# A change to a kernel

A Trainium2 kernel in raw Bass. Each change is traced through the code before it is run; then its result is given, and at the end why.

## The inputs

From the reference program:

~~~python
kernel_name = 'mk_macaron_d2_jaxref_r8_a08d59'
~~~

The reference program's inputs, by name, type and shape:

~~~text
L0_attn_x: float32 [8, 256, 256]
L0_attn_W_in: float32 [1024, 256]
L0_attn_conv_w: float32 [512, 4]
L0_attn_conv_b: float32 [512]
L0_attn_Wx: float32 [160, 512]
L0_attn_dt_ln_w: float32 [128]
L0_attn_b_ln_w: float32 [16]
L0_attn_c_ln_w: float32 [16]
L0_attn_Wdt: float32 [512, 128]
L0_attn_dt_bias: float32 [512]
L0_attn_A: float32 [512, 16]
L0_attn_D: float32 [512]
L0_attn_Wout: float32 [256, 512]
L0_ffn_gate_w: float32 [16, 256]
L0_ffn_w13: float32 [16, 352, 256]
L0_ffn_w2: float32 [16, 256, 176]
L0_ffn_sw13: float32 [704, 256]
L0_ffn_sw2: float32 [256, 352]
L1_attn_Wq: float32 [256, 256]
L1_attn_bq: float32 [256]
L1_attn_Wk: float32 [256, 256]
L1_attn_bk: float32 [256]
L1_attn_Wv: float32 [256, 256]
L1_attn_bv: float32 [256]
L1_attn_Wo: float32 [256, 256]
L1_attn_bo: float32 [256]
L1_ffn_SU_ug: float32 [256]
L1_ffn_SU_dp: float32 [1024]
L1_ffn_Wscale_ug: float32 [2048]
L1_ffn_Wscale_dp: float32 [256]
L1_ffn_W_up: float32 [1024, 256]
L1_ffn_W_gate: float32 [1024, 256]
L1_ffn_W_down: float32 [256, 1024]
~~~

## The kernel

This version passes the check below. Parts that the changes do not touch are left out, as marked.

~~~python
from contextlib import ExitStack
import numpy as np
import concourse.bass as bass
from concourse import mybir
F32 = mybir.dt.float32
F32R = mybir.dt.float32r
ALU = mybir.AluOpType
ACT = mybir.ActivationFunctionType
AX_X = mybir.AxisListType.X
P = 128
BATCH, SEQ, HID = 8, 256, 256
TOK = BATCH * SEQ
# ... lines 13 to 29 left out
class Sem:
    def __init__(self, k, name, per=0, credit=0, passes=0, total=0):
        self.per, self.key = per, k.kind + name
        key = self.key
        if key in k.used:
            self.sem, self.base = k.used[key]
        else:
            self.sem, self.base = k.ctx.enter_context(k.nc.semaphore(key)), credit
            if credit:
                k.credits.append(self)
        k.used[key] = self.sem, self.base + (total or passes * per)
    def at(self, count, it=0):
        v = it * self.per + (count + self.base)
        assert not isinstance(v, int) or v > 0, (self.key, count, it)
        return v
# ... lines 45 to 48 left out
        self.psum = ctx.enter_context(nc.psum_tensor("psum", [P, 8, 512], F32))
# ... lines 50 to 79 left out
    def at(self, name, shape, dt, off):
        return self.nc.alloc_sbuf_tensor_at(name, list(shape), dt, offset=off)
# ... lines 82 to 96 left out
    at = tile * P
# ... lines 98 to 114 left out
class Tail:
# ... lines 116 to 118 left out
        self.two = False
# ... lines 120 to 152 left out
        c, self.two = NCH - 1, True
# ... lines 154 to 170 left out
        self.two = False
    def bank(self, p=1):
# ... lines 173 to 242 left out
        for kb in range(KB):
# ... lines 244 to 271 left out
    def choose(self, e, c, bank, part=None):
# ... lines 273 to 282 left out
        if part in (None, 0):
            over = red.unsqueeze(2).broadcast_to([P, t, NEXP])
# ... lines 285 to 309 left out
        step(e.tensor_tensor(lg, lg, inv.unsqueeze(2).broadcast_to([P, t, NEXP]), ALU.mult))
# ... lines 311 to 412 left out
    def __init__(self, k, tag, sizes, pack, gates, before, tail, handed=False):
# ... lines 414 to 417 left out
        self.tiles, G = sum(sizes), max(sizes)
        self.G = G
        self.before, self.tail = before, tail
# ... lines 421 to 493 left out
    def first(self, e, tiles=None):
# ... lines 495 to 506 left out
        at, cols = i % self.PIECES, slice(c * CHUNK, (c + 1) * CHUNK)
# ... lines 508 to 754 left out
        t, ps = self.tail, self.k.psum
# ... lines 756 to 779 left out
        t, ps = self.tail, self.k.psum
# ... lines 781 to 851 left out
class Scan:
# ... lines 853 to 868 left out
    def __init__(self, k, tag, ins, before, tail, table):
        self.k, self.ins, self.before, self.tail, self.table = k, ins, before, tail, table
        k.kind = tag
        self.s_load, self.s_wh, self.s_wl = Sem(k, "load"), Sem(k, "wh"), Sem(k, "wl")
        self.s_one, self.s_zero, self.s_diag = Sem(k, "one"), Sem(k, "zero"), Sem(k, "diag")
# ... lines 874 to 910 left out
        at = a.off
# ... lines 912 to 916 left out
        self.hp = new("conv_in", [P, 2, 2, SEQ + KCONV - 1])
# ... lines 918 to 984 left out
    def early(self, e):
        e.wait_ge(self.s_load.sem, 16 * self.LOADS)
        w, step = self.raw.shape[1] // 4, self.PACE
        for n in range(4):
            if n % 2 == 0:
                e.wait_ge(self.prev.s_hL.sem, self.prev.s_hL.at(step + 1))
                step += 1
            e.tensor_copy(self.wH[:, n * w:(n + 1) * w], self.raw[:, n * w:(n + 1) * w]).then_inc(self.s_wh.sem, 1)
        e.wait_ge(self.s_wh.sem, self.s_wh.at(4))
        for n in range(4):
            if n % 2 == 0:
                e.wait_ge(self.prev.s_hL.sem, self.prev.s_hL.at(step + 1))
                step += 1
            e.tensor_tensor(self.wL[:, n * w:(n + 1) * w], self.raw[:, n * w:(n + 1) * w],
                            self.wH[:, n * w:(n + 1) * w].bitcast(F32), ALU.subtract).then_inc(self.s_wl.sem, 1)
        e.memset(self.mean[0][:], 1.0 / RANK).then_inc(self.s_one.sem, 1)
        e.memset(self.eps[:], EPS).then_inc(self.s_one.sem, 1)
        e.memset(self.hp[:, :, :, 0:KCONV - 1], 0.0).then_inc(self.s_one.sem, 1)
        for m in range(IB):
            e.wait_ge(self.prev.s_hL.sem, self.prev.s_hL.at(step + 1))
            step += 1
            for tap in range(KCONV):
                e.tensor_scalar(self.taps[:, m, tap, :], self.k.ident[:], self.cw[:, m, tap:tap + 1], None,
                                ALU.mult).then_inc(self.s_diag.sem, 1)
        for m in range(IB):
            e.tensor_scalar(self.Dd[:, m, :], self.k.ident[:], self.D[:, m:m + 1], None,
                            ALU.mult).then_inc(self.s_diag.sem, 1)
    def pool(self, e):
        def inputs(q):
# ... lines 1014 to 1021 left out
            e.tensor_tensor(self.st[q % self.NBUF][:], self.dtu[:, 2 * h:2 * h + 2, :],
                            self.Bs[:, q % self.RING, :].unsqueeze(1).broadcast_to([P, 2, CHUNK]),
# ... lines 1024 to 1115 left out
    def tensor(self, e):
        k, ps = self.k, self.k.psum
# ... lines 1118 to 1125 left out
        def conv(c, m, bank, part):
            e.wait_ge(self.s_hp.sem, self.s_hp.at(4 * c + m + 1))
            for tap in range(2 * part, 2 * part + 2):
                x = e.matmul(ps[:, bank, :].rearrange("p (s t) -> p s t", s=2), self.taps[:, m, tap, :],
                             self.hp[:, m % 2, :, tap:tap + SEQ], start=(tap == 0), stop=(tap == KCONV - 1))
# ... lines 1131 to 1179 left out
        def begin():
# ... lines 1181 to 1202 left out
            e.matmul(ps[:, self.BANK, :], self.pick[:, 0:1].broadcast_to([P, P]), self.bc[:, 0, :], start=True,
                     stop=True).then_inc(self.s_b0.sem, 1)
            e.wait_ge(self.s_relu.sem, self.s_relu.at(2))
        def spread(q):
# ... lines 1207 to 1210 left out
            e.matmul(ps[:, 6, :], self.pick[:, x:x + 1].broadcast_to([P, P]), self.bc[:, c % 2, :], start=True,
# ... lines 1212 to 1234 left out
        for i, bank in enumerate(self.ENDS):
# ... lines 1236 to 1238 left out
    def scalar(self, e):
        k, ps = self.k, self.k.psum
# ... lines 1241 to 1243 left out
        def first_tap(i):
            e.wait_ge(self.s_hp.sem, self.s_hp.at(i + 1))
            e.activation(self.u(0, i).rearrange("p (s t) -> p s t", s=2), self.hp[:, i % 2, :, 0:SEQ], ACT.Copy,
# ... lines 1247 to 1342 left out
        for it, bank in ((("h0", 0), 0), (("h1", 0), 1), (("v0", 0), None), (("h2", 0), 2), (("v1", 0), None),
                         (("h3", 0), 3), (("v2", 0), None), (("v3", 0), None)):
# ... lines 1345 to 1376 left out
    def vector(self, e):
        k, ps = self.k, self.k.psum
        def convolve(i):
# ... lines 1380 to 1382 left out
            for tap in range(1, KCONV):
                x, w = self.hp[:, i % 2, :, tap:tap + SEQ], self.cw[:, i, tap:tap + 1]
# ... lines 1385 to 1394 left out
        def weigh(q):
            st = self.st[q % self.NBUF]
            e.wait_ge(self.s_scan.sem, self.s_scan.at(q + 1))
            e.wait_ge(self.s_C.sem, self.s_C.at(q + 1))
            e.tensor_tensor(st[:], st[:], ps[:, 6, :].unsqueeze(1).broadcast_to([P, 2, CHUNK]), ALU.mult).then_inc(self.s_z.sem, 1)
        def gate(c, h):
            b, m = 2 * c + h, slice(2 * h, 2 * h + 2)
            e.wait_ge(self.s_y.sem, self.s_y.at(NST * (b + 1)))
            e.wait_ge(self.s_sg.sem, self.s_sg.at(4 * c + 2 * h + 2))
            if c:
                e.wait_ge(self.s_o.sem, self.s_o.at(4 * c))
            e.tensor_tensor(self.yg[:, m, :], ps[:, 4:6, :], self.sg[:, m, :], ALU.mult).then_inc(self.s_yg.sem, 1)
        def add(c, p, bank=self.BANK):
            e.wait_ge(self.s_o.sem, self.s_o.at(4 * c + 2 * p + 2))
            x = k.X[:, 4 * c + 2 * p:4 * c + 2 * p + 2, :].rearrange("p j f -> p (j f)")
            e.tensor_tensor(x, x, ps[:, bank, :], ALU.add).then_inc(self.tail.s_add.sem, 1)
        def low(c, p):
            self.tail.home = ps[:, self.BANK, :]
            self.tail.low(e, c, p)
            self.tail.home = None
        tail = self.before
        self.prev.freed(e)
        e.wait_ge(self.s_load.sem, 16 * self.LOADS)
        e.tensor_copy(self.pick[:], self.eye[:])
        for b in range(2):
            e.tensor_copy(self.bc[64:P, b, :], self.eye[64:P, 0:1].broadcast_to([64, CHUNK]))
        for i in range(IB):
            convolve(i)
        for p in range(2):
            tail.stats(e, NCH - 1, p)
        for p in range(2):
            tail.norm(e, NCH - 1, p)
        self.normed(e, 0, 0)
        tail.both(e, NCH - 1, 0)
        self.normed(e, 0, 1)
        e.memset(ps[:, 0:4, :].rearrange("p b (s t) -> p (b s) t", s=2)[:, :, 0], 0.0).then_inc(self.s_zero.sem, 1)
        e.wait_ge(self.s_nm.sem, self.s_nm.at(2))
        e.tensor_copy(self.bc[0:2 * NST, 0, :], self.wt[1][:]).then_inc(self.s_bH.sem, 1)
        self.rows_lo(e, 0)
        tail.both(e, NCH - 1, 1)
        self.first_steps(e)
        e.wait_ge(self.s_b0.sem, self.s_b0.at(1))
        e.wait_ge(self.s_dtu.sem, self.s_dtu.at(1))
        e.tensor_tensor(self.st[0][:], self.dtu[:, 0:2, :], ps[:, self.BANK, :].unsqueeze(1).broadcast_to([P, 2, CHUNK]),
                        ALU.mult).then_inc(self.s_m.sem, 1)
        for q in range(self.N):
            c, r = divmod(q, self.UNITS)
            scan(q)
            if c and r in (4, 12):
                add(c - 1, 0 if r == 4 else 1)
            if c == NCH - 1 and r in (14, 20):
                low(0, r // 20)
            weigh(q)
            if q and r % NST == 0:
                gate((q - 1) // self.UNITS, 0 if r else 1)
            if c == NCH - 1 and r in (5, 12):
                self.tail.stats(e, 0, int(r == 12))
        gate(NCH - 1, 1)
        for p in range(2):
            self.tail.stats(e, 1, p)
        for p in range(2):
            add(NCH - 1, p, self.ENDS[p])
        if not self.next:
            self.tail.final(self.tail.dve, e)
class Attention:
    UNITS = 8
    N = NCH * UNITS
    ROWS = 3 * HD + 2
    PAIRS = HEADS // 2
    JOBS = {(0, 1): ("v1", 0), (1, 1): ("q0", 1), (2, 0): ("ln0", -1), (2, 1): ("k0", 1), (3, 1): ("out1", -1),
            (4, 1): ("q1", 1), (5, 1): ("k1", 1), (6, 0): ("ln1", -1), (6, 1): ("v0", 1), (7, 1): ("out0", 0)}
    BANK = 7
    def __init__(self, k, tag, ins, before, tail, rows, fixed):
        self.k, self.ins, self.before, self.tail = k, ins, before, tail
        self.rows, self.fixed = rows, fixed
        k.kind = tag
        self.s_load, self.s_wh, self.s_wl = Sem(k, "load"), Sem(k, "wh"), Sem(k, "wl")
        self.s_fix, self.s_kept, self.s_fill = Sem(k, "fix"), Sem(k, "kept"), Sem(k, "fill")
        self.s_one, self.s_bo = Sem(k, "one"), Sem(k, "bo")
        self.s_in, self.s_hi, self.s_lo = Sem(k, "in"), Sem(k, "hi"), Sem(k, "lo")
# ... lines 1475 to 1481 stand in the diff
        self.s_vp, self.s_v = Sem(k, "vp"), Sem(k, "v")
        self.s_oH, self.s_oL, self.s_out = Sem(k, "oH"), Sem(k, "oL"), Sem(k, "out")
        self.prior, last = {}, ("v1", 0)
        for c in range(NCH):
            for u in range(self.UNITS):
                for slot in range(2):
                    job = self.job(c, u, slot)
                    if job:
                        self.prior[job], last = last, job
        self.prior["out1", NCH - 1] = last
        a = Arena(k, tag)
        new = a.new
        self.pt = new("pT", [P, 2, 3, CHUNK])
        self.p0, self.p1 = new("p0", [P, 3, 4, P]), new("p1", [P, 3, 4, SEQ])
        self.v = new("v", [P, 4, self.PAIRS, 3 * HD])
        assert a.off <= k.arena + Glu.FFN_LOW
        a.off = k.arena + Glu.FFN_LOW
        self.st = [new(f"stack{i}", [P, KB, 4, CHUNK], F32R) for i in range(2)]
        W = KB * HID
        self.wH, self.wL = new("w_hi", [P, 4 * W], F32R), new("w_lo", [P, 4 * W], F32R)
        assert a.off <= Glu.early_at(k)
        a.off = Glu.ffn_raw_at(k)
        self.raw, self.mraw = new("w_raw", [P, 4 * W]), new("mask_raw", [P, P])
        assert a.off <= k.nc.sbuf_usable_end
        own = Arena(k, tag)
        own.off = k.gate_at
        new = own.new
        self.mask, self.one = new("mask", [P, P], F32R), new("ident_r", [P, P], F32R)
        self.bo = new("bo", [P, HID])
        self.bq, self.bk, self.bv = new("bq", [P, KB]), new("bk", [P, KB]), new("bv", [P, KB])
        self.bqs = new("bq_scaled", [P, KB])
        self.nm = new("neg_max", [P, 3, 8])
        self.sum, self.rec = new("p_sum", [P, 3, 8]), new("recip", [P, 3, 8])
        assert own.off <= k.gate_at + 4 * TOK
        acc = Arena(k, tag)
        acc.off = k.acc_at
        self.fix = [acc.new(n, [64, CHUNK], t) for n, t in (("fix", F32), ("fix_hi", F32R), ("fix_lo", F32R))]
        acc.off = k.acc_at
        self.oH, self.oL = acc.new("o_hi", [P, KB, CHUNK], F32R), acc.new("o_lo", [P, KB, CHUNK], F32R)
        self.stH, self.stL = acc.new("rows_hi", [P, 2, CHUNK], F32R), acc.new("rows_lo", [P, 2, CHUNK], F32R)
    LOADS = 10
    def job(self, c, u, slot):
        name, ahead = self.JOBS.get((u, slot), (None, 0))
        if not name or name == "v1" and c == 0 or name == "out1" and c == 0 or c + ahead >= NCH:
            return None
        return name, c + ahead
    @staticmethod
    def unit(n):
        c, u = divmod(n, 8)
        return c, u // 4, u // 2 % 2, u % 2
    def head(self, y, g):
        half, x = y // 2, 2 * g + y % 2
        return slice(64 * half, 64 * half + self.ROWS), x
    def weight(self, which, kb):
        at = (which * KB + kb) * HID
        return self.wH[:, at:at + HID], self.wL[:, at:at + HID]
    def read(self, e):
        e.wait_ge(self.s_pv.sem, self.s_pv.at(self.N))
    def freed(self, e):
        e.wait_ge(self.s_out.sem, self.s_out.at(2 * NCH))
    def norm_of(self, c):
        return (self.tail, c) if c >= 0 else (self.before, NCH - 1)
    def guest(self, part, e, c, slot):
        tail, c = self.norm_of(c)
        tail.home = self.k.psum[:, self.BANK, :]
        {"pe": tail.pe, "act": tail.act, "low": tail.low}[part](e, c, slot)
        tail.home = None
    def load(self, e):
        i = self.ins
        for n, w in enumerate(("Wq", "Wk", "Wv", "Wo")):
            e.dma_start(self.raw[:, n * KB * HID:(n + 1) * KB * HID], i[w]).then_inc(self.s_load.sem, 16)
        for dst, name in ((self.mraw, "mask"), (self.bq, "bq"), (self.bk, "bk"), (self.bv, "bv"), (self.fix[0], "fixed")):
            e.dma_start(dst[:], i[name]).then_inc(self.s_load.sem, 16)
        e.dma_start(self.bo[:], i["bo"].partition_broadcast(P)).then_inc(self.s_load.sem, 16)
    def sync(self, e):
        self.prev.prev.freed(e)
        e.wait_ge(self.prev.s_wH.sem, self.prev.s_wH.at(FFN_TILES))
        e.wait_ge(self.prev.s_wL.sem, self.prev.s_wL.at(FFN_TILES))
        self.load(e)
        e.wait_ge(self.s_fix.sem, self.s_fix.at(2))
# ... lines 1562 to 1564 left out
        for kb in range(KB):
            for half in range(2):
                r = 64 * half + 3 * HD
                e.dma_start(self.st[0][r:r + 2, kb, :, :].bitcast(F32),
                            self.fixed[0][32:34, :].unsqueeze(1).broadcast_to([2, 4, CHUNK])
# ... lines 1570 to 1593 left out
    def pool(self, e):
        def bias(c):
            e.wait_ge(self.before.s_xs.sem, self.before.s_xs.at(2, c))
            x = self.k.X[:, 4 * c:4 * c + 4, :]
            e.tensor_tensor(x, x, self.bo[:].unsqueeze(1).broadcast_to([P, 4, HID]), ALU.add).then_inc(self.s_bo.sem, 1)
        def divide(n):
            e.wait_ge(self.s_rec.sem, self.s_rec.at(n + 1))
            r = n % 3
            for at, p, w in ((0, self.p0[:, r, :, :], P), (4, self.p1[:, r, :, :], SEQ)):
                m = e.tensor_tensor(p, p, self.rec[:, r, at:at + 4].unsqueeze(2).broadcast_to([P, 4, w]), ALU.mult)
# ... lines 1604 to 1607 left out
        self.prev.freed(e)
        e.memset(self.v[:], 0.0).then_inc(self.s_one.sem, 1)
        divide(0)
        for n in range(self.N):
            c, u = divmod(n, self.UNITS)
            if n + 1 < self.N:
                divide(n + 1)
            if u in (0, 4):
                tail, tc = self.norm_of(c - 1)
                tail.pool(e, tc, u // 2)
            if c == 0 and u == 6:
                bias(NCH - 1)
    def vacant(self, e, job):
        name, c = self.prior[job]
        n = int(name[-1])
        if name in ("q0", "k0", "q1", "k1"):
            e.wait_ge(self.s_lo.sem, self.s_lo.at(self.block(name, c) + 1))
        elif name in ("v0", "v1"):
            e.wait_ge(self.s_v.sem, self.s_v.at(2 * c + n + 1))
        elif name in ("out0", "out1"):
            e.wait_ge(self.tail.s_add.sem, self.tail.s_add.at(n + 1, c))
        else:
            tail, c = self.norm_of(c)
            e.wait_ge(tail.s_xL.sem, tail.s_xL.at(n + 1, c))
    @staticmethod
    def block(name, c):
        return 4 * c + ("q0", "k0", "q1", "k1").index(name)
    def project(self, e, name, c, bank):
        k, which, kb = self.k, "qk".index(name[0]), int(name[1])
        cols = slice(c * CHUNK, (c + 1) * CHUNK)
        self.before.ready(e, c)
        for b in range(KB):
            wH, wL = (w[:, kb * P:(kb + 1) * P] for w in self.weight(which, b))
            m = three(e, k.psum[:, bank, :], wH, wL, k.xH[:, b, cols], k.xL[:, b, cols], b == 0, b == KB - 1)
        m.then_inc(self.s_in.sem, 1)
    def beside_pe(self, e, j):
        if j == 15:
            e.wait_ge(self.s_wl.sem, self.s_wl.at(1))
            self.project(e, "q0", 0, 4)
        if j == 16:
            self.project(e, "k0", 0, 7)
        if j == 18:
            e.wait_ge(self.s_lo.sem, self.s_lo.at(2))
    def tensor(self, e):
        k, ps = self.k, self.k.psum
        def values(c, p, bank):
            self.before.ready(e, c)
            for j in range(2):
                cols = slice(c * CHUNK + (2 * p + j) * P, c * CHUNK + (2 * p + j + 1) * P)
                for b in range(KB):
                    m = three(e, ps[:, bank, j * HID:(j + 1) * HID], k.xH[:, b, cols], k.xL[:, b, cols],
                              *self.weight(2, b), j == 0 and b == 0, j == 1 and b == KB - 1)
            m.then_inc(self.s_vp.sem, 1)
        def output(c, p):
            e.wait_ge(self.s_oL.sem, self.s_oL.at(4 * c + p + 3))
            for j in range(2):
                cols = slice((2 * p + j) * P, (2 * p + j + 1) * P)
                for b in range(KB):
                    m = three(e, ps[:, self.BANK, j * HID:(j + 1) * HID], self.oH[:, b, cols], self.oL[:, b, cols],
                              *self.weight(3, b), j == 0 and b == 0, j == 1 and b == KB - 1)
            m.then_inc(self.s_out.sem, 1)
        def job(c, u, slot):
            it = self.job(c, u, slot)
            if not it:
                return
            self.vacant(e, it)
            name, c = it
            n = int(name[-1])
            if name[0] in "qk":
                self.project(e, name, c, self.BANK)
            elif name[0] == "v":
                values(c, n, self.BANK)
            elif name[0:3] == "out":
                output(c, n)
            else:
                self.guest("pe", e, c, 2 * n + 1)
        def scores(n):
            c, kb, b, g = self.unit(n)
            if n % 4 == 0:
                for i in range(2):
# ... lines 1688 to 1715 stand in the diff
            m.then_inc(self.s_S.sem, 1)
        def turn(n):
            e.wait_ge(self.s_p.sem, self.s_p.at(n + 1))
            for t in range(3):
                if n and t < 2:
                    e.wait_ge(self.s_pt01.sem, self.s_pt01.at(2 * n - 1 + t))
                elif n:
                    e.wait_ge(self.s_pt2.sem, self.s_pt2.at(n))
                for x in range(4):
                    if t == 2:
                        block = self.p1[:, n % 3, x, P:]
                    elif x % 2:
                        block = self.p1[:, n % 3, 2 * t + x // 2, 0:P]
                    else:
                        block = self.p0[:, n % 3, 2 * t + x // 2, :]
                    m = e.transpose(ps[:, 3 + t, x * P:(x + 1) * P], block, k.ident[:])
                m.then_inc(self.s_T.sem, 1)
        def weigh(n):
            c, kb, b, g = self.unit(n)
            e.wait_ge(self.s_v.sem, self.s_v.at(2 * c + b + 1))
            if n > 1 and g == 0:
                e.wait_ge(self.s_oL.sem, self.s_oL.at(n // 2))
            for t in range(2):
                for x in range(4):
                    if t == 0 and x % 2 == 0:
                        e.wait_ge(self.s_pt01.sem, self.s_pt01.at(2 * n + x // 2 + 1))
                    elif x == 0:
                        e.wait_ge(self.s_pt2.sem, self.s_pt2.at(n + 1))
                    v = self.v[:, 2 * b + t, 4 * kb + x, g * HD:(g + 2) * HD]
                    at = 32 * x
                    if t == 0:
                        m = e.matmul(ps[at:at + 32, 6, 0:SEQ], v, self.pt[:, n % 2, x // 2, x % 2 * SEQ:(x % 2 + 1) * SEQ],
                                     start=(g == 0), stop=False)
                    else:
                        m = e.matmul(ps[at:at + 32, 6, P:SEQ], v, self.pt[:, n % 2, 2, x * P:(x + 1) * P],
                                     start=False, stop=(g == 1))
            m.then_inc(self.s_pv.sem, 1)
        e.wait_ge(self.s_fill.sem, self.s_fill.at(16 * 6 * KB))
        scores(0)
        self.project(e, "q1", 0, 3)
        self.project(e, "k1", 0, 4)
        scores(1)
        self.prev.taken(e, NCH - 1)
        values(0, 0, 5)
        values(0, 1, self.BANK)
        for n in range(self.N):
            c, u = divmod(n, self.UNITS)
            if n + 2 < self.N:
                scores(n + 2)
            job(c, u, 0)
            if n == 0:
                e.wait_ge(self.s_lo.sem, self.s_lo.at(4))
                e.wait_ge(self.s_v.sem, self.s_v.at(1))
            turn(n)
            if n:
                weigh(n - 1)
            job(c, u, 1)
        weigh(self.N - 1)
        self.next.gu(e, 0)
        c = NCH - 1
        self.vacant(e, ("out1", c))
        output(c, 1)
    def beside_act(self, e, j):
        W = KB * HID
        if j == 12:
            e.wait_ge(self.s_load.sem, self.s_load.at(16 * self.LOADS))
            e.activation(self.wH[:, 0:W], self.raw[:, 0:W], ACT.Copy, scale=HD ** -0.5)
        if j == 13:
            e.activation(self.wH[:, W:], self.raw[:, W:], ACT.Copy).then_inc(self.s_wh.sem, 1)
        if j == 16:
            self.rows_hi(e, "q0", 0, 4)
        if j == 17:
            self.rows_hi(e, "k0", 0, 7)
    def beside_dve(self, e, j):
        W = KB * HID
        if j == 13:
            e.wait_ge(self.s_load.sem, self.s_load.at(16 * self.LOADS))
            e.tensor_scalar(self.bqs[:], self.bq[:], HD ** -0.5, None, ALU.mult)
            e.tensor_copy(self.mask[:], self.mraw[:])
            e.tensor_copy(self.one[:], self.k.ident[:])
# ... lines 1796 to 1810 left out
        n, i, kb = self.block(name, c), "qk".index(name[0]), int(name[1])
# ... lines 1812 to 1818 left out
        n, i, kb = self.block(name, c), "qk".index(name[0]), int(name[1])
# ... lines 1820 to 1823 left out
    def scalar(self, e):
        k, ps = self.k, self.k.psum
# ... lines 1826 to 1833 left out
        def out_hi(m):
# ... lines 1835 to 1838 left out
            e.activation(self.oH[:, kb, b * SEQ:(b + 1) * SEQ], ps[:, 6, 0:SEQ], ACT.Identity,
# ... lines 1840 to 1852 left out
        def exps(n, part):
# ... lines 1854 to 1864 left out
            for x in range(4):
                m = e.activation(self.p1[:, n % 3, x, :], ps[:, 1 + x // 2, x % 2 * SEQ:(x % 2 + 1) * SEQ], ACT.Exp,
                                 bias=self.nm[:, n % 3, 4 + x:5 + x], accum_out=self.sum[:, n % 3, 4 + x:5 + x])
            m.then_inc(self.s_exp.sem, 1)
# ... lines 1869 to 1901 left out
    def vector(self, e):
        k, ps = self.k, self.k.psum
        def out_lo(m):
            c, kb, b, _ = self.unit(2 * m + 1)
            e.wait_ge(self.s_oH.sem, self.s_oH.at(m + 1))
            at = slice(b * SEQ, (b + 1) * SEQ)
            e.scalar_tensor_tensor(self.oL[:, kb, at], ps[:, 6, 0:SEQ], self.bv[:, kb:kb + 1],
# ... lines 1909 to 1934 left out
        def recip(n):
            e.wait_ge(self.s_exp.sem, self.s_exp.at(n + 1))
# ... lines 1937 to 1979 left out
class Prep:
# ... lines 1981 to 2061 left out
        for kb, op in enumerate((ALU.add, ALU.subtract)):
# ... lines 2063 to 2065 left out
        for kb in range(KB):
# ... lines 2067 to 2070 left out
    def pool(self, e):
# ... lines 2072 to 2094 left out
        for t in range(0, FFN_TILES, 2):
# ... lines 2096 to 2098 left out
            e.tensor_tensor(self.d[1][:, t:t + 2, :], self.d[1][:, t:t + 2, :],
                            self.cd[:].unsqueeze(1).broadcast_to([P, 2, HID]), ALU.mult).then_inc(self.s_d.sem, 1)
def program(nc, ins, out, stages=6):
    with ExitStack() as ctx:
# ... lines 2103 to 2160 left out
        def _(e):
# ... lines 2162 to 2165 left out
            parts[1].early(e)
# ... lines 2167 to 2189 left out
def layout(inputs):
# ... lines 2191 to 2223 left out
    heads = {"Wv": a["L1_attn_Wv"][:, order], "Wo": a["L1_attn_Wo"][order], "bv": a["L1_attn_bv"][order]}
    for name in "qkvo":
        out["W" + name] = blocks(heads.get("W" + name, a["L1_attn_W" + name])).reshape(P, -1)
    for name in "qkv":
        out["b" + name] = heads.get("b" + name, a["L1_attn_b" + name]).reshape(-1, P).T
# ... lines 2229 to 2232 left out
    fixed[:HEADS] = np.tile(-slopes[:, None] * (SEQ - 1 - np.arange(SEQ, dtype=f32))[None, :], (1, 2))
    fixed[32:] = 1.0
    out["fixed"] = fixed
    out["mask"] = np.where(np.arange(P)[None, :] > np.arange(P)[:, None], MASKED, 0.0).astype(f32)
# ... lines 2237 to 2247 left out
def kernel(**inputs):
# ... lines 2249 to 2254 left out
    out = nc.dram_tensor("out", [BATCH, SEQ, HID], F32, kind="ExternalOutput").ap()
    program(nc, ins, out)
    return run_bass_kernel_spmd(nc, [arrays], core_ids=[0]).results[0]["out"]
~~~

## The check

Each version is built for the chip and then run in the instruction-level simulator with its race detector on. The run must end, and the outputs must be finite and agree with the reference within bounds. A version can fail by a data race, a semaphore race, a deadlock, NaN or inf, wrong values, a read of memory that it has not written, or a refusal by the build. The simulator fills memory that was never written with NaN and refuses most reads of bytes that still belong to an earlier tile.

## Change 1, to the kernel above

~~~diff
--- before.py
+++ after.py
@@ -1475,7 +1475,6 @@
         self.s_row = [Sem(k, f"row{i}") for i in range(2)]
         self.s_stack = [[Sem(k, f"stack{i}_{kb}") for kb in range(KB)] for i in range(2)]
         self.s_SA, self.s_S, self.s_nA, self.s_nB = Sem(k, "SA"), Sem(k, "S"), Sem(k, "nA"), Sem(k, "nB")
-        self.s_left = Sem(k, "left")
         self.s_eA, self.s_exp, self.s_rec = Sem(k, "eA"), Sem(k, "exp"), Sem(k, "rec")
         self.s_p, self.s_T = Sem(k, "p"), Sem(k, "T")
         self.s_pt01, self.s_pt2, self.s_pv = Sem(k, "pt01"), Sem(k, "pt2"), Sem(k, "pv")
@@ -1688,28 +1687,27 @@
                     e.wait_ge(self.s_stack[i][kb].sem, self.s_stack[i][kb].at(96 * (c + 1)))
             if n:
                 e.wait_ge(self.s_eA.sem, self.s_eA.at(n))
-                e.wait_ge(self.s_exp.sem, self.s_exp.at(n))
             q, kk = self.st
             def early(y):
                 r, x = self.head(y, g)
                 return e.matmul(ps[:, 0, y * P:(y + 1) * P], q[r, kb, x, b * SEQ:b * SEQ + P],
-                                kk[r, kb, x, b * SEQ:b * SEQ + P], start=(y == 0), stop=False)
+                                kk[r, kb, x, b * SEQ:b * SEQ + P], start=False, stop=(y == 3))
             def late(y):
                 r, x = self.head(y, g)
-                e.matmul(ps[:, 1 + y // 2, y % 2 * SEQ:(y % 2 + 1) * SEQ], q[r, kb, x, b * SEQ + P:(b + 1) * SEQ],
-                         kk[r, kb, x, b * SEQ:(b + 1) * SEQ], start=(y % 2 == 0), stop=False)
-            early(0)
-            late(2)
-            early(1).then_inc(self.s_left.sem, 1)
-            late(3)
-            late(0)
-            e.wait_ge(self.s_left.sem, self.s_left.at(n + 1))
-            early(2)
-            late(1)
-            early(3)
-            m = e.matmul(ps[:, 0, :].rearrange("p (x t) -> p x t", x=4), self.one[:],
-                         self.mask[:].unsqueeze(1).broadcast_to([P, 4, P]), start=False, stop=True)
+                return e.matmul(ps[:, 1 + y // 2, y % 2 * SEQ:(y % 2 + 1) * SEQ], q[r, kb, x, b * SEQ + P:(b + 1) * SEQ],
+                                kk[r, kb, x, b * SEQ:(b + 1) * SEQ], start=(y % 2 == 0), stop=False)
+            def masked(y, heads):
+                e.matmul(ps[:, 0, y * P:(y + heads) * P].rearrange("p (x t) -> p x t", x=heads), self.one[:],
+                         self.mask[:].unsqueeze(1).broadcast_to([P, heads, P]), start=(y == 0), stop=False)
+            for y in range(4):
+                if y % 2 == 0:
+                    masked(y, 2)
+                m = early(y)
             m.then_inc(self.s_SA.sem, 1)
+            if n:
+                e.wait_ge(self.s_exp.sem, self.s_exp.at(n))
+            for y in (0, 2, 1, 3):
+                late(y)
             for y in range(2):
                 m = e.matmul(ps[:, 1 + y, :].rearrange("p (x t) -> p x t", x=2)[:, :, P:], self.one[:],
                              self.mask[:].unsqueeze(1).broadcast_to([P, 2, P]), start=False, stop=True)
~~~

### Trace

1. Hunks in order.
 - Hunk 1 drops the semaphore `s_left`, named `left`.
 - Hunk 2a, in `scores(n)`, drops the `s_exp.at(n)` wait at the head and keeps `s_eA.at(n)`.
 - Hunk 2b gives `early(y)` (bank 0, columns 128y to 128y+127) `start=False, stop=(y == 3)`.
 - Hunk 2c makes `late(y)` (banks 1 and 2) return its instruction.
 - Hunk 2d replaces the single bank 0 mask matmul by `masked(y, 2)`, issued before heads 0 and 2.
 - Hunk 2e sets the order masked, early, early, masked, early, early, inc `s_SA`; then wait `s_exp.at(n)`; then late 0, 2, 1, 3. The mask matmuls of banks 1 and 2 and the inc of `s_S` stay.

2. Names. `s_left` had one definition, one increment and one wait among the printed lines, all of them removed. Every occurrence shown is gone. Semaphores are keyed by name, with bases from `k.used[key]`, so dropping one name shifts no other count.

3. Geometry. `v` is sliced `g * HD:(g + 2) * HD` into 32 output partitions, so HD = 16 and ROWS = 50. `head(0)` and `head(1)` use partitions 0 to 49. `head(2)` and `head(3)` use 64 to 113. The early matmuls therefore come from two row tiles, 0 and 64, into one bank. The masks contract over all 128 rows (`self.one[:]`, [P, P]).

4. Accumulation bits in bank 0. The Trainium skill's PSUM page says a first matmul with the start flag clears the bits of the whole 2 KiB bank over the quadrants written; later ones overwrite where the bit is clear and add where it is set.
 - `masked(0, 2)`: `start=True`, 128 output partitions, so all four quadrants clear. It writes columns 0 to 255 and sets those bits.
 - `early(0)` adds on 0 to 127, and `early(1)` adds on 128 to 255.
 - `masked(2, 2)`: `start=(y == 0)` is False. Columns 256 to 511 have clear bits, so it overwrites stale scores of n-1 with the mask.
 - `early(2)` adds on 256 to 383, and `early(3)` on 384 to 511.
 Every column ends as mask + score. The sum matches the old one except for the order of two addends; the mask is 0 at kept positions, so those are exact.

5. Is `stop=True` on `early(3)` alone enough, since it covers only columns 384 to 511? The stop flag has no effect on the chip by the same rules. `values` in the passing code also stops only at j = 1, with the first 256 columns never covered by a stopping matmul, and those are read afterwards. The same form is in use, and the bits are unaffected.

6. Operand shapes. `ps[:, 0, 0:256]` rearranged to [P, 2, 128] matches `mask.unsqueeze(1).broadcast_to([P, 2, P])`. For y = 2 it is columns 256 to 511. Both fit one bank. Dtypes are F32R on both sides, as in the mask matmuls for banks 1 and 2, which use [P, 2, P] as well.

7. Row tiles in bank 0. The removed wait on `s_left` held `early(2)` until `early(1)` had completed. Can the two now write bank 0 together? The skill says different row tiles must not write the same bank at the same time, and that software must ensure this. Between them now stands `masked(2, 2)`, which occupies all 128 rows: it shares rows 0 to 63 with `early(1)` and rows 64 to 127 with `early(2)`. Matmuls start and complete in program order on TensorE, and concurrency is described for tiles whose row groups differ. The full-height matmul overlaps each neighbour's row group, so it cannot run beside either, and `early(1)` precedes `early(2)` through it. The old code relied on this same relation in one direction: `early(3)` on row tile 64 was followed by the full mask in bank 0 with no wait. The opposite direction, full then tile, is new in this function (`masked(0, 2)` then `early(0)`). It too overlaps in rows. Whether the checker chains order through the full matmul or demands a semaphore for each pair is not visible; this stays the main risk.

8. Row tiles in banks 1 and 2. `late(0)` uses bank 1 and tile 0. `late(2)` uses bank 2 and tile 64. `late(1)` uses bank 1 and tile 0. `late(3)` uses bank 2 and tile 64. Each bank receives only one row tile before its full mask. `early(3)` in bank 0 beside `late(0)` in bank 1 is in another bank. The start flags (`y % 2 == 0`) fall on late 0 and late 2, each first in its bank.

9. Moved wait, bank 0. At n = 0 neither wait applies. At n = 1 the masks need exps(0) to be through with bank 0, and `s_eA.at(1)` stands before them. The increment of `s_eA` is in the left-out part of `exps`; its split into parts and the later `s_exp` on the `p1` activations (banks 1 and 2) fit `s_eA` as the bank 0 part. VectorE's maxima of bank 0 feed `nm`, which is the bias of those activations, so they come earlier in the chain. At n = 31 the wait is `s_eA.at(31)`, the same shape.

10. Moved wait, banks 1 and 2. The `p1` activations read `ps[:, 1 + x // 2, ...]` and the last increments `s_exp`. `e.wait_ge(self.s_exp.sem, self.s_exp.at(n))` stands before the first `late`, so those banks are free before they are written.

11. `s_SA` now fires before any late matmul. A reader of bank 0 after it sees all six contributions, since the increment sits on `early(3)` and matmuls complete in order. A waiter on `s_SA` that also needed the late matmuls would be exposed, but the waiting lines are left out. `s_S` still sits on the final mask of bank 2 and follows everything.

12. Does the earlier read of `self.mask` and `self.one` reach unwritten bytes? They are written in `beside_dve` at j == 13. In scores(0) all head waits, `s_fill` before the call and `s_stack` inside it, still precede `masked`. Between them and the old mask matmul stood only the TensorE-own `s_left` wait, which carried nothing from VectorE. Nothing protecting these bytes was lost.

13. Deadlock. PE waits on `s_eA.at(n)`, then on `s_exp.at(n)`: the same values as before, the second one later. `s_SA` is released sooner. No new cycle can form from a delayed wait on an earlier unit, and the self-wait is gone.

14. Weighing. Bits, columns, shapes, bank reuse and counts all close. The riskiest new access is `early(2)` writing bank 0 from row tile 64 soon after `early(1)` from tile 0; the full-height `masked(2, 2)` between them closes it. The leftover doubt is a race report on that pair. The forecast is that the version passes.

Verdict before the run: it passes the check (chance of passing: 81 in 100).

### Result

The version failed with a data race.

~~~text
PsumBankConflict: PSUM bank conflict (core 0): PE WRITE(psum) and the earlier PE WRITE(psum) both use PSUM bank 0, partitions 0-31, and nothing orders them: the earlier instruction is PE instruction #6604 and engine PE is only synchronized with PE instructions through #6577. PSUM collision: two Tensor Engine matmuls from different row tiles (stationary operands at SBUF partitions 0 and 64, tiling mode 64x128) write the same PSUM bank quadrant (partitions 0-127 and 0-127) without ordering. The PE array runs different row tiles of one tiling mode concurrently; on trn2 this is NRT error 1004 (PSUM_COLLISION) at 4 or more fp32 columns per matmul and silently wrong sums at 1-2 columns.
Prior Instruction I-18247 :  PE Matmult out=[dt.float32@psum_set+128:[[4096, 128], [1, 128]]] in=[dt.float32r@attn_stack1_178_set+512:[[4096, 50], [1, 128]], dt.float32r@attn_stack0_177_set+512:[[4096, 50], [1, 128]]] start_tensor_calc=False stop_tensor_calc=False tile_size=(64, 128) tile_position=(0, 0) 
Current Instruction I-18249 :  PE Matmult out=[dt.float32@psum_set+256:[[4096, 128], [1, 128]]] in=[dt.float32r@attn_stack1_178_set+262144:[[4096, 50], [1, 128]], dt.float32r@attn_stack0_177_set+262144:[[4096, 50], [1, 128]]] start_tensor_calc=False stop_tensor_calc=False tile_size=(64, 128) tile_position=(64, 0) 
~~~

## Trying a fix

Step 7's main risk is the fault: I-18247 is `early(1)` (psum+128, tile (0, 0)), I-18249 is `early(2)` (psum+256, tile (64, 0)); `masked(2, 2)` between them supplies no order that the checker takes. Dropping `s_left` set it off; `early(2)` must again wait for `early(1)` to complete.

~~~diff
--- before.py
+++ after.py
@@ -1476,4 +1476,5 @@
         self.s_stack = [[Sem(k, f"stack{i}_{kb}") for kb in range(KB)] for i in range(2)]
         self.s_SA, self.s_S, self.s_nA, self.s_nB = Sem(k, "SA"), Sem(k, "S"), Sem(k, "nA"), Sem(k, "nB")
+        self.s_left = Sem(k, "left")
         self.s_eA, self.s_exp, self.s_rec = Sem(k, "eA"), Sem(k, "exp"), Sem(k, "rec")
         self.s_p, self.s_T = Sem(k, "p"), Sem(k, "T")
@@ -1703,5 +1704,9 @@
                 if y % 2 == 0:
                     masked(y, 2)
+                if y == 2:
+                    e.wait_ge(self.s_left.sem, self.s_left.at(n + 1))
                 m = early(y)
+                if y == 1:
+                    m.then_inc(self.s_left.sem, 1)
             m.then_inc(self.s_SA.sem, 1)
             if n:
~~~

Each `scores(n)` increments `s_left` once, on `early(1)`, and waits for n + 1 before `early(2)`, so both tile 0 writes are complete before tile 64 starts. The count matches and the increment precedes its wait in program order. The split masks and the earlier `s_SA` stay. The remaining risk is a left-out reader that took `s_SA` as covering more than bank 0; the printed waits make that unlikely. Chance of passing: 88 in 100.

The patched version passed the check.

The run confirms that a completion wait between the two row tiles satisfies the check, with the split masks and early `s_SA` kept; the patched version was not run on a chip. The patch cures the fault and gives up only the removal of `s_left`. The forecast's "the printed waits make that unlikely" is a guess: no printed line waits on `s_SA`. The pass bears it out.

## Why change 1 failed

The deciding rule is in the Trainium skill's PSUM page and in the message: different row tiles must not write one bank at the same time, and software must order them. The checker does not take the full-height matmul as that order.

Before the change, `e.wait_ge(self.s_left.sem, self.s_left.at(n + 1))` supplied it: an increment attached to a matmul fires on its completion, and `early(0)` completes before `early(1)`.

An overlapping pair would raise error 1004 on trn2. Whether `masked(2, 2)` keeps the pair apart on silicon was not run.

The trace in hindsight. Step 7 found the exact pair and then closed it with "`early(1)` precedes `early(2)` through it". It assumed that a matmul sharing rows with each neighbour serializes them. The skill's in-order start and completion does not grant this: its packed tiles complete in order and still overlap.

Its precedent is true of the old code but does not reach the failing pair. In the old code `early(3)` before the full mask is a tile against a full-array matmul, not tile 0 against tile 64 of one tiling mode. For the tile 0 to tile 64 crossing in bank 0 the old code paid for a semaphore, and `s_left` had no other printed use.

Step 14 repeats the unsupported closure, although step 7 had left the checker's view open. The bank 0 bit arithmetic in step 4 and the bank and tile list in step 8 hold.

To carry over. When a change removes a TensorE wait, or reorders matmuls around one, list the row tile and PSUM bank of the matmuls on each side. If two row tiles of one tiling mode write one bank in a common 32-partition quadrant, require a completion wait or an explicit drain between them, and do not accept a full-height matmul in between as a substitute.
